# A change to a kernel

A Trainium2 kernel in Tile for eight cores. Each change is traced through the code before it is run; then its result is given, and at the end why.

## The inputs

From the reference program:

~~~python
kernel_name = 'mk_metaformer_d1_conv_nhwc256_f90abe'
~~~

The reference program's inputs, by name, type and shape, before any split over the cores:

~~~text
x: bfloat16 [4, 64, 64, 256]
L0_conv_kernel: bfloat16 [3, 3, 256, 256]
L0_conv_bias: bfloat16 [256]
L0_conv_offset_kernel: bfloat16 [3, 3, 256, 27]
L0_conv_offset_bias: bfloat16 [27]
L0_ffn_router_w: bfloat16 [8, 256]
L0_ffn_w1: bfloat16 [8, 256, 256]
L0_ffn_b1: bfloat16 [8, 256]
L0_ffn_w2: bfloat16 [8, 256, 256]
L0_ffn_b2: bfloat16 [8, 256]
~~~

## The kernel

This version passes the check below.

~~~python
import numpy as np
import concourse.bass as bass
from concourse import mybir
from concourse.libnrt import PhysicalAddress, get_dma_mask_from_physical, logical_to_physical_core_id
from concourse.masks import make_identity
F32 = mybir.dt.float32
BF16 = mybir.dt.bfloat16
FP16 = mybir.dt.float16
I32 = mybir.dt.int32
I16 = mybir.dt.int16
ALU = mybir.AluOpType
ACT = mybir.ActivationFunctionType
AX = mybir.AxisListType
NG = 16
NE = 8
Y_LIM = 4.5
X_LIM = 5.5
def input_shard_spec():
    return {"x": (("core_a", "core_b"), None, None, None)}
def _tables():
    p = np.arange(128)
    c4, r = (p % 64) % 4, p // 64
    k = np.arange(9)
    base = np.zeros((128, 2, 9), np.float32)
    base[:, 0, :] = (r - 0.5)[:, None] + (k // 3 - 1)[None, :]
    base[:, 1, :] = (c4 - 1.5)[:, None] + (k % 3 - 1)[None, :]
    wc = np.zeros((128, 2), np.float32)
    wc[:, 0] = (p % 40) // 4 - 4.5
    wc[:, 1] = 4 * (p // 40) + p % 4 - 5.5
    msk = np.ones((2, 128, 20), np.float32)
    msk[0, :, 0:2] = 0.0
    msk[1, :, 18:20] = 0.0
    org = np.zeros((2, 128, 2, 16), np.float32)
    for hh in range(2):
        org[hh, :, 0, :] = 32 * hh + 2 * np.arange(16)[None, :]
        org[hh, :, 1, :] = (4 * ((p % 64) // 4))[:, None]
    return base, wc, msk, org
def kernel(tc, ins, outs):
    nc = tc.nc
    V, S, T, G, SP = nc.vector, nc.scalar, nc.tensor, nc.gpsimd, nc.sync
    x, out = ins["x"], outs[0]
    pid = nc.partition_id()
    h = pid % 2
    base_np, wc_np, msk_np, org_np = _tables()
    base_d = nc.inline_tensor(base_np, name="t_base")
    wc_d = nc.inline_tensor(wc_np, name="t_wc")
    msk_d = nc.inline_tensor(msk_np, name="t_msk")
    org_d = nc.inline_tensor(org_np, name="t_org")
    from contextlib import ExitStack
    with ExitStack() as st:
        cp = st.enter_context(tc.tile_pool(name="const", bufs=1))
        sp = st.enter_context(tc.tile_pool(name="small", bufs=2))
        dp = st.enter_context(tc.tile_pool(name="dram", bufs=1, space=bass.MemoryType.DRAM))
        pp = st.enter_context(tc.tile_pool(name="psum", bufs=1, space=bass.MemoryType.PSUM))
        wp = st.enter_context(tc.tile_pool(name="work", bufs=2))
        xpad = dp.tile([18, 40, 4, 256], BF16, name="xpad")
        co = dp.tile([NG, 3, 128, 9], FP16, name="co")
        cbd = dp.tile([4, NE * 512], BF16, name="cbd")
        xfull = dp.tile([4096, 256], BF16, name="xfull")
        X = cp.tile([128, 20, 256], BF16, name="X")
        xf = x[0]
        def rows(r0, n):
            return xf[bass.ds(r0, n), :, :].rearrange("(i r) c d -> (r c) i d", r=2)
        SP.dma_start(out=X[:, 0:2, :], in_=rows(28 * h, 4))
        SP.dma_start(out=X[:, 2:6, :], in_=rows(32 * h, 8))
        SP.dma_start(out=X[:, 6:10, :], in_=rows(32 * h + 8, 8))
        SP.dma_start(out=X[:, 10:14, :], in_=rows(32 * h + 16, 8))
        SP.dma_start(out=X[:, 14:18, :], in_=rows(32 * h + 24, 8))
        SP.dma_start(out=X[:, 18:20, :], in_=rows(28 * h + 32, 4))
        msk = cp.tile([128, 20], F32, name="msk")
        S.dma_start(out=msk[:], in_=msk_d[bass.ds(h, 1), :, :].rearrange("o p i -> (o p) i"))
        Wof = cp.tile([128, 18, 27], BF16, name="Wof")
        S.dma_start(out=Wof[:], in_=ins["L0_conv_offset_kernel"].rearrange("a b (h p) f -> p (a b h) f", p=128))
        ob = cp.tile([1, 27], BF16, name="ob")
        S.dma_start(out=ob[:], in_=ins["L0_conv_offset_bias"].rearrange("(o f) -> o f", o=1))
        base = cp.tile([128, 2, 9], F32, name="base")
        S.dma_start(out=base[:], in_=base_d[:, :, :])
        wcs = cp.tile([128, 2], F32, name="wcs")
        S.dma_start(out=wcs[:], in_=wc_d[:, :])
        cb_ = cp.tile([128, 256], BF16, name="cb_")
        S.dma_start(out=cb_[:], in_=ins["L0_conv_bias"].rearrange("(o f) -> o f", o=1).broadcast_to([128, 256]))
        b1r = cp.tile([16, 128], BF16, name="b1r")
        S.dma_start(out=b1r[:], in_=ins["L0_ffn_b1"].rearrange("e (h p) -> (e h) p", p=128))
        b2 = cp.tile([8, 256], BF16, name="b2")
        S.dma_start(out=b2[:], in_=ins["L0_ffn_b2"][:, :])
        rwr = cp.tile([8, 256], BF16, name="rwr")
        S.dma_start(out=rwr[:], in_=ins["L0_ffn_router_w"][:, :])
        ident = cp.tile([128, 128], BF16, name="ident")
        make_identity(nc, ident[:])
        ones = cp.tile([1, 128], BF16, name="ones")
        V.memset(ones[:], 1.0)
        onec = cp.tile([128, 1], BF16, name="onec")
        V.memset(onec[:], 1.0)
        zer = cp.tile([40, 4 * 256], BF16, name="zer")
        V.memset(zer[:], 0.0)
        G.dma_start(out=xpad[0].rearrange("r c d -> r (c d)"), in_=zer[:])
        G.dma_start(out=xpad[17].rearrange("r c d -> r (c d)"), in_=zer[:])
        nwc = cp.tile([128, 2], F32, name="nwc")
        Wc = cp.tile([128, 18, 256], BF16, name="Wc")
        w1 = cp.tile([128, NE, 2, 256], BF16, name="w1")
        w2 = cp.tile([128, NE, 2, 256], BF16, name="w2")
        b1 = cp.tile([128, 16], F32, name="b1")
        rw = cp.tile([128, 2, 8], BF16, name="rw")
        mhalf = cp.tile([128, 8], F32, name="mhalf")
        V.memset(mhalf[:], -0.5)
        def rsqrt_pool(var, n, eps, y):
            ve = sp.tile([128, n], F32, name=f"ve{n}")
            G.tensor_scalar(ve[:], var, eps, None, ALU.add)
            G.tensor_tensor(y, ve[:], mhalf[:, 0:n], ALU.pow)
        def rsqrt(var, n, eps, y):
            ve = sp.tile([128, n], F32, name=f"rs_ve{n}")
            V.tensor_scalar(ve[:], var, eps, None, ALU.add)
            ii = sp.tile([128, n], I32, name=f"rs_i{n}")
            V.tensor_scalar(ii[:], ve[:].bitcast(I32), 1, None, ALU.logical_shift_right)
            V.tensor_scalar(y.bitcast(I32), ii[:], -1.0, float(0x5F3759DF), ALU.mult, ALU.add)
            t = sp.tile([128, n], F32, name=f"rs_t{n}")
            for _ in range(3):
                V.tensor_tensor(t[:], y, y, ALU.mult)
                V.scalar_tensor_tensor(t[:], t[:], -0.5, ve[:], ALU.mult, ALU.mult)
                V.scalar_tensor_tensor(y, t[:], 1.5, y, ALU.add, ALU.mult)
        def layer_norm_tiles(src, dst, n, eps, mask):
            mv = sp.tile([128, n, 2], F32, name=f"mv{n}")
            for i in range(n):
                bs = sp.tile([128, 6], F32, name="bs")
                V.bn_stats(bs[:], src[:, i, :])
                V.bn_aggr(mv[:, i, :], bs[:])
            rstd = sp.tile([128, n], F32, name=f"rstd{n}")
            rsqrt(mv[:, :, 1], n, eps, rstd[:])
            if mask is not None:
                V.tensor_tensor(rstd[:], rstd[:], mask, ALU.mult)
            for i in range(n):
                V.tensor_scalar(dst[:, i, :], src[:, i, :], mv[:, i, 0:1], rstd[:, i:i + 1], ALU.subtract, ALU.mult)
        p1 = tc.tile_pool(name="p1", bufs=1)
        p1s = p1.__enter__()
        xnT = p1s.tile([128, 3, 2, 36, 64], BF16, name="xnT")
        G.memset(xnT[:, 0, :, :, 0:1], 0.0)
        G.memset(xnT[:, 2, :, :, 63:64], 0.0)
        cot = cp.tile([128, NG, 3, 9], FP16, name="cot")
        far = cp.tile([128, 4, 2], F32, name="far")
        xns, pos = {}, {}
        TS = [(0, 5), (5, 10), (10, 15), (15, 20)]
        GS = [(0, 2), (2, 7), (7, 12), (12, 16)]
        mvs, rss, nms = {}, {}, {}
        def a_st(ch):
            t0, t1 = TS[ch]
            n = t1 - t0
            mv = mvs[ch] = sp.tile([128, n, 2], F32, name="mvA")
            bs = sp.tile([128, n, 6], F32, name="bsA")
            for i in range(n):
                V.bn_stats(bs[:, i, :], X[:, t0 + i, :])
            for i in range(n):
                V.bn_aggr(mv[:, i, :], bs[:, i, :])
            rs = rss[ch] = sp.tile([128, n], F32, name="rsA")
            rsqrt_pool(mv[:, :, 1], n, 1e-6, rs[:])
            G.tensor_tensor(rs[:], rs[:], msk[:, t0:t1], ALU.mult)
        def a_xn(ch):
            t0, t1 = TS[ch]
            n, mv, rs = t1 - t0, mvs[ch], rss[ch]
            xn = xns[ch] = p1s.tile([128, n, 256], BF16, name="xn", tag="xn", bufs=3)
            nv = n if ch == 0 else 3
            if nv < n:
                nm = sp.tile([128, n], F32, name="nmA")
                V.scalar_tensor_tensor(nm[:], mv[:, :, 0], -1.0, rs[:], ALU.mult, ALU.mult)
            for i in range(nv):
                V.tensor_scalar(xn[:, i, :], X[:, t0 + i, :], mv[:, i, 0:1], rs[:, i:i + 1], ALU.subtract, ALU.mult)
            for i in range(nv, n):
                S.activation(xn[:, i, :], X[:, t0 + i, :], ACT.Identity, bias=nm[:, i:i + 1], scale=rs[:, i:i + 1])
        def a_xs(ch):
            for i in range(*TS[ch]):
                SP.dma_start(out=xpad[1:17, 2 * i].rearrange("q c d -> q (c d)"), in_=xns[ch][0:64, i - TS[ch][0], :])
        def a_xw(ch):
            for i in range(*TS[ch]):
                G.dma_start(out=xpad[1:17, 2 * i + 1].rearrange("q c d -> q (c d)"), in_=xns[ch][64:128, i - TS[ch][0], :])
        def a_rows(ch):
            tiles = [i for i in range(*TS[ch]) if 1 <= i <= 18]
            return tiles, 2 * tiles[0] - 2, 2 * tiles[-1]
        def a_tp(ch):
            xn = xns[ch]
            tiles, ro, re = a_rows(ch)
            for hh in range(2):
                pt = pp.tile([128, len(tiles), 128], BF16, name="pt", tag="cv", bufs=2)
                for m, i in enumerate(tiles):
                    T.transpose(pt[:, m, :], xn[:, i - TS[ch][0], 128 * hh:128 * hh + 128], ident[:])
                S.copy(xnT[:, 1, hh, ro:re, :], pt[:].rearrange("p n (r c) -> p (n r) c", r=2))
        def a_sh(ch):
            _, ro, re = a_rows(ch)
            for hh in range(2):
                src = xnT[:, 1, hh, ro:re, :]
                V.tensor_copy(xnT[:, 0, hh, ro:re, 1:64], src[:, :, 0:63])
                V.tensor_copy(xnT[:, 2, hh, ro:re, 0:63], src[:, :, 1:64])
        def a_off(ch):
            g0, g1 = GS[ch]
            po = pos[ch] = pp.tile([128, g1 - g0, 27], F32, name="po", tag="ph2", bufs=2)
            for g in range(g0, g1):
                T.matmul(po[:, g - g0, :], lhsT=ones[:], rhs=ob[:], start=True, stop=False)
                n = 0
                for k in range(9):
                    for hh in range(2):
                        n += 1
                        r0 = 2 * g + k // 3 + 1
                        T.matmul(po[:, g - g0, :], lhsT=xnT[:, k % 3, hh, r0:r0 + 2, :], rhs=Wof[:, 2 * k + hh, :],
                                 start=False, stop=(n == 18))
        def a_co(ch):
            g0, g1 = GS[ch]
            m, po = g1 - g0, pos[ch]
            th = sp.tile([128, m, 9], F32, name=f"th{m}")
            S.activation(th[:], po[:, :, 18:27], ACT.Tanh, scale=0.5)
            V.tensor_tensor(cot[:, g0:g1, 0:2, :], po[:, :, 0:18].rearrange("p g (k a) -> p g a k", a=2),
                            base[:].rearrange("p (o a) k -> p o a k", o=1).broadcast_to([128, m, 2, 9]), ALU.add)
            V.tensor_scalar(cot[:, g0:g1, 2, :], th[:], 0.5, 0.5, ALU.mult, ALU.add)
            SP.dma_start(out=co[g0:g1].rearrange("g a p k -> p (g a) k"), in_=cot[:, g0:g1].rearrange("p g a k -> p (g a) k"))
            ab = sp.tile([128, m, 2, 9], FP16, name=f"ab{m}")
            V.tensor_scalar(ab[:].bitcast(I16), cot[:, g0:g1, 0:2, :].bitcast(I16), 0x7FFF, None, ALU.bitwise_and)
            V.tensor_reduce(far[:, ch, :], ab[:].rearrange("p g a k -> p a g k"), axis=AX.XY, op=ALU.max)
        Ss, wins, cobs = {}, {}, {}
        def fetch(g):
            cob = cobs[g] = wp.tile([128, 3, 1152], FP16, name="cob", bufs=5)
            SP.dma_start(out=cob[0:120].rearrange("p a t -> p (a t)"), in_=bass.AP(co.tensor, co[g].offset, [[0, 120], [1, 3456]]))
            win = wins[g] = wp.tile([120, 16, 256], BF16, name="win", bufs=4)
            for d in range(3):
                SP.dma_start(out=win[40 * d:40 * d + 40],
                             in_=xpad[d:d + 16, 2 * g:2 * g + 10].rearrange("q r c d -> (r c) q d"))
        def weights(g):
            cob = cobs[g][0:120]
            S.activation(cob[:, 1], cob[:, 1], ACT.Abs, bias=nwc[0:120, 1:2])
            V.tensor_scalar(cob[:, 0], cob[:, 0, :], wcs[0:120, 0:1], None, ALU.subtract)
            V.tensor_scalar(cob[:, 0].bitcast(I16), cob[:, 0].bitcast(I16), 0x7FFF, None, ALU.bitwise_and)
            V.tensor_scalar(cob[:, 1], cob[:, 1], 1.0, 1.0, ALU.min, ALU.subtract)
            V.tensor_scalar(cob[:, 0], cob[:, 0], 1.0, 1.0, ALU.min, ALU.subtract)
            G.tensor_tensor(cob[:, 0], cob[:, 0], cob[:, 2], ALU.mult)
        def weights2(g):
            cob = cobs[g][0:120]
            V.tensor_tensor(cob[:, 1], cob[:, 1], cob[:, 0], ALU.mult)
            Ss[g] = cob[:, 1].rearrange("p (r j c k) -> p r j c k", r=2, j=16, c=4)
        bils = {}
        def hats(g, fill=lambda: None):
            win, Sv = wins[g], Ss[g]
            bil = bils[g] = wp.tile([128, 2, 9, 128], BF16, name="bil", bufs=2)
            j0 = 0
            for nj in (6, 5, 5):
                for hh in range(2):
                    ph = pp.tile([128, 512], F32, name="ph", bufs=4)
                    ov = ph[:, 0:72 * nj].rearrange("p (k r j c) -> p r j c k", k=9, r=2, j=nj)
                    for jj in range(nj):
                        T.matmul(ov[:, :, jj], lhsT=win[:, j0 + jj, 128 * hh:128 * hh + 128],
                                 rhs=Sv[:, :, j0 + jj], start=True, stop=True)
                    bo = bil[:, hh].rearrange("p k (r q) -> p (k r) q", r=2)[:, :, 4 * j0:4 * (j0 + nj)]
                    src = ph[:, 0:72 * nj].rearrange("p (k q) -> p k q", q=4 * nj)
                    if hh == 1 and j0 < 11:
                        V.tensor_copy(bo, src)
                    else:
                        S.copy(bo, src)
                    if hh == 1 and j0 < 11:
                        fill()
                j0 += nj
        def far_samples():
            with tc.tile_pool(name="slow", bufs=1) as fp, tc.tile_pool(name="slow2", bufs=2) as f2:
                org = fp.tile([128, 2, 16], F32, name="org")
                SP.dma_start(out=org[:], in_=org_d[bass.ds(h, 1)].rearrange("o p a g -> (o p) a g"))
                with tc.For_i(0, 16, 1) as it:
                    xi = f2.tile([128, 2, 256], BF16, name="xi")
                    SP.dma_start(out=xi[:], in_=xf[bass.ds(it * 4, 4), :, :].rearrange("(i r) c d -> (r c) i d", r=2))
                    xo = f2.tile([128, 2, 256], BF16, name="xo")
                    layer_norm_tiles(xi, xo, 2, 1e-6, None)
                    SP.dma_start(out=xfull[bass.ds(it * 256, 256), :].rearrange("(i p) d -> p i d", p=128), in_=xo[:])
                shp = [128, 16, 9]
                ft = lambda nm: fp.tile(shp, F32, name=nm)
                W, inw, pos = [[None] * 2, [None] * 2], [[None] * 2, [None] * 2], [[None] * 2, [None] * 2]
                for a, (sh, lo, hi) in enumerate(((0.5, -4.0, 5.0), (1.5, -4.0, 7.0))):
                    u, f0, tmp = ft(f"u{a}"), ft(f"f{a}"), ft(f"tmp{a}")
                    V.tensor_scalar(u[:], cot[:, :, a, :], 100.0, -100.0, ALU.min, ALU.max)
                    V.tensor_scalar(u[:], u[:], sh, None, ALU.add)
                    V.tensor_scalar(f0[:], u[:], -0.5, None, ALU.add)
                    V.tensor_scalar(f0[:], f0[:], 12582912.0, None, ALU.add)
                    V.tensor_scalar(f0[:], f0[:], -12582912.0, None, ALU.add)
                    for c in range(2):
                        if c:
                            V.tensor_scalar(f0[:], f0[:], 1.0, None, ALU.add)
                        w, iw, ps = ft(f"w{a}{c}"), ft(f"iw{a}{c}"), ft(f"ps{a}{c}")
                        V.tensor_tensor(w[:], u[:], f0[:], ALU.subtract)
                        V.tensor_scalar(tmp[:], w[:], -1.0, None, ALU.mult)
                        V.tensor_tensor(w[:], w[:], tmp[:], ALU.max)
                        V.tensor_scalar(w[:], w[:], -1.0, 1.0, ALU.mult, ALU.add)
                        V.tensor_scalar(w[:], w[:], 0.0, None, ALU.max)
                        V.tensor_scalar(iw[:], f0[:], lo, None, ALU.is_ge)
                        V.tensor_scalar(tmp[:], f0[:], hi, None, ALU.is_le)
                        V.tensor_tensor(iw[:], iw[:], tmp[:], ALU.mult)
                        V.tensor_tensor(ps[:], f0[:], org[:, a, :].rearrange("p (g o) -> p g o", o=1).broadcast_to(shp), ALU.add)
                        V.tensor_scalar(tmp[:], ps[:], 0.0, None, ALU.is_ge)
                        V.tensor_tensor(w[:], w[:], tmp[:], ALU.mult)
                        V.tensor_scalar(tmp[:], ps[:], 63.0, None, ALU.is_le)
                        V.tensor_tensor(w[:], w[:], tmp[:], ALU.mult)
                        V.tensor_scalar(ps[:], ps[:], 0.0, 63.0, ALU.max, ALU.min)
                        W[a][c], inw[a][c], pos[a][c] = w, iw, ps
                wt = fp.tile([128, 16, 36], F32, name="wt")
                ix = fp.tile([128, 16, 36], I32, name="ix")
                tq = ft("tq")
                for cy in range(2):
                    for cx in range(2):
                        sl = slice(9 * (2 * cy + cx), 9 * (2 * cy + cx) + 9)
                        V.tensor_tensor(tq[:], inw[0][cy][:], inw[1][cx][:], ALU.mult)
                        V.tensor_scalar(tq[:], tq[:], -1.0, 1.0, ALU.mult, ALU.add)
                        V.tensor_tensor(tq[:], tq[:], W[0][cy][:], ALU.mult)
                        V.tensor_tensor(tq[:], tq[:], W[1][cx][:], ALU.mult)
                        V.tensor_tensor(wt[:, :, sl], tq[:], cot[:, :, 2, :], ALU.mult)
                        V.scalar_tensor_tensor(tq[:], pos[0][cy][:], 64.0, pos[1][cx][:], ALU.mult, ALU.add)
                        V.tensor_copy(ix[:, :, sl], tq[:])
                with tc.For_i(0, 16, 1) as it:
                    wg = f2.tile([128, 36], F32, name="wg")
                    V.tensor_copy(wg[:], wt[:, bass.ds(it, 1), :].rearrange("p o q -> p (o q)"))
                    ig = f2.tile([128, 36], I32, name="ig")
                    V.tensor_copy(ig[:], ix[:, bass.ds(it, 1), :].rearrange("p o q -> p (o q)"))
                    pc = pp.tile([128, 256], F32, name="pcs", tag="cv", bufs=2)
                    for k in range(9):
                        acc = None
                        for c in range(4):
                            q = 9 * c + k
                            gt = f2.tile([128, 256], BF16, name="gt")
                            G.indirect_dma_start(out=gt[:], out_offset=None, in_=xfull[:, :],
                                                 in_offset=bass.IndirectOffsetOnAxis(ap=ig[:, q:q + 1], axis=0))
                            na = f2.tile([128, 256], F32 if c < 3 else BF16, name="ac" if c < 3 else "acb")
                            if c == 0:
                                V.tensor_scalar(na[:], gt[:], wg[:, q:q + 1], None, ALU.mult)
                            else:
                                V.scalar_tensor_tensor(na[:], gt[:], wg[:, q:q + 1], acc[:], ALU.mult, ALU.add)
                            acc = na
                        ptf = pp.tile([128, 2, 128], BF16, name="ptf", tag="cv", bufs=2)
                        for hh in range(2):
                            T.transpose(ptf[:, hh, :], acc[:, 128 * hh:128 * hh + 128], ident[:])
                        sm = f2.tile([128, 2, 128], BF16, name="sm")
                        V.tensor_copy(sm[:], ptf[:])
                        for hh in range(2):
                            T.matmul(pc[:], lhsT=sm[:, hh, :], rhs=Wc[:, 2 * k + hh, :],
                                     start=(k == 0 and hh == 0), stop=(k == 8 and hh == 1))
                    xg = X[:, bass.ds(it + 2, 1), :].rearrange("p o d -> p (o d)")
                    V.tensor_tensor(xg, xg, pc[:], ALU.add)
        ms = st.enter_context(tc.manual_schedule())
        for k in range(3):
            SP.dma_start(out=Wc[:, 6 * k:6 * k + 6, :], in_=ins["L0_conv_kernel"][k].rearrange("b (h p) f -> p (b h) f", p=128))
        a_st(0)
        a_st(1)
        a_xn(0)
        a_xs(0)
        a_xw(0)
        a_tp(0)
        a_st(2)
        a_xn(1)
        a_xs(1)
        a_xw(1)
        a_tp(1)
        a_sh(0)
        a_off(0)
        a_st(3)
        a_xn(2)
        a_tp(2)
        a_co(0)
        fetch(0)
        fetch(1)
        a_xs(2)
        a_xw(2)
        a_sh(1)
        a_off(1)
        G.tensor_scalar(nwc[:], wcs[:], -1.0, None, ALU.mult)
        a_xn(3)
        a_xs(3)
        a_xw(3)
        a_tp(3)
        a_sh(2)
        a_off(2)
        a_sh(3)
        a_off(3)
        a_co(1)
        fetch(2)
        weights(0)
        a_co(2)
        weights2(0)
        a_co(3)
        fm = sp.tile([128, 2], F32, name="fm")
        V.tensor_reduce(fm[:], far[:].rearrange("p c a -> p a c"), axis=AX.X, op=ALU.max)
        fy = sp.tile([128, 1], F32, name="fy")
        V.tensor_scalar(fy[:], fm[:, 0:1], X_LIM - Y_LIM, None, ALU.add)
        fb = sp.tile([128, 1], BF16, name="fb")
        V.tensor_tensor(fy[:], fy[:], fm[:, 1:2], ALU.max)
        V.tensor_scalar(fb[:], fy[:], X_LIM, None, ALU.is_gt)
        pf = pp.tile([1, 256], F32, name="pf", tag="cv", bufs=2)
        T.matmul(pf[:, 0:1], lhsT=onec[:], rhs=fb[:], start=True, stop=True)
        fi = sp.tile([1, 1], I32, name="fi")
        V.tensor_copy(fi[:], pf[:, 0:1])
        pt = pp.tile([128, 3, 16], BF16, name="ptb", tag="cv", bufs=2)
        T.transpose(pt[:, 0, 0:16], b1r[:], ident[0:16, 0:16])
        T.transpose(pt[:, 1, 0:8], rwr[:, 0:128], ident[0:8, 0:8])
        T.transpose(pt[:, 2, 0:8], rwr[:, 128:256], ident[0:8, 0:8])
        V.tensor_copy(b1[:], pt[:, 0, :])
        V.tensor_copy(rw[:], pt[:, 1:3, 0:8])
        weights(1)
        hats(0)
        fetch(3)
        weights2(1)
        weights(2)
        p1.__exit__(None, None, None)
        flag = nc.values_load(fi[0:1, 0:1], min_val=0, max_val=128)
        with tc.If(flag > 0):
            far_samples()
        mp = st.enter_context(tc.tile_pool(name="moe", bufs=2))
        O = [cp.tile([128, 4, 256], BF16, name=f"O{b}") for b in range(4)]
        EV = dp.tile([NG * 8, 128, 256], BF16, name="EV")
        state, toks = {}, {}
        def conv(g):
            b = g // 4
            if g % 4 == 0:
                state[b] = dict(
                    tokT=mp.tile([128, 2, 512], BF16, name="tokT", bufs=3),
                    lg=sp.tile([128, 4, 8], F32, name="lg"),
                    basef=mp.tile([128, 4, 256], F32, name="basef", bufs=3))
            bil = bils[g]
            pc = pp.tile([128, 256], F32, name="pc", tag="cv", bufs=2)
            for k in range(9):
                for hh in range(2):
                    T.matmul(pc[:], lhsT=bil[:, hh, k, :], rhs=Wc[:, 2 * k + hh, :], start=(k == 0 and hh == 0), stop=(k == 8 and hh == 1))
            return pc
        xbs = {}
        def residual(g):
            xbs[g] = wp.tile([128, 256], F32, name="xb", bufs=3)
            G.tensor_tensor(xbs[g][:], X[:, g + 2, :], cb_[:], ALU.add)
        def ln2(g, pc):
            t = wp.tile([128, 256], F32, name="t", bufs=3)
            V.tensor_tensor(t[:], pc[:], xbs[g][:], ALU.add)
            bs = sp.tile([128, 6], F32, name="bs2")
            mv = sp.tile([128, 2], F32, name="mv2")
            V.bn_stats(bs[:], t[:])
            V.bn_aggr(mv[:], bs[:])
            rstd = sp.tile([128, 1], F32, name="rstdB", bufs=3)
            nm = sp.tile([128, 1], F32, name="nm2", bufs=3)
            nmm = sp.tile([128, 1], F32, name="nmm2")
            G.tensor_scalar(nmm[:], mv[:, 0:1], -1.0, None, ALU.mult)
            rsqrt_pool(mv[:, 1:2], 1, 1e-5, rstd[:])
            G.tensor_tensor(nm[:], nmm[:], rstd[:], ALU.mult)
            lns[g] = t, nm, rstd
        lns = {}
        def ln2b(g):
            t, nm, rstd = lns[g]
            tok = toks[g] = wp.tile([128, 256], BF16, name="tok")
            S.activation(tok[:], t[:], ACT.Identity, bias=nm[:], scale=rstd[:])
            G.tensor_tensor(state[g // 4]["basef"][:, g % 4, :], t[:], tok[:], ALU.add)
        def tr(g):
            s, gb, tok = state[g // 4], g % 4, toks[g]
            pt = pp.tile([128, 2, 128], BF16, name="pt2", tag="cv", bufs=2)
            for hh in range(2):
                T.transpose(pt[:, hh, :], tok[:, 128 * hh:128 * hh + 128], ident[:])
            S.copy(s["tokT"][:, :, 128 * gb:128 * gb + 128], pt[:])
        def logits(g):
            s, gb = state[g // 4], g % 4
            pl = pp.tile([128, 8], F32, name="pl", tag="cv", bufs=2)
            for hh in range(2):
                T.matmul(pl[:], lhsT=s["tokT"][:, hh, 128 * gb:128 * gb + 128], rhs=rw[:, hh, :], start=(hh == 0), stop=(hh == 1))
            V.tensor_copy(s["lg"][:, gb, :], pl[:])
        def router(b):
            s = state[b]
            lg = s["lg"]
            bc = lambda ap: ap.broadcast_to([128, 4, 8])
            m8 = sp.tile([128, 4, 8], F32, name="m8")
            for i in range(4):
                V.max(m8[:, i, :], lg[:, i, :])
            d = sp.tile([128, 4, 8], F32, name="d")
            V.tensor_tensor(d[:], lg[:], bc(m8[:, :, 0:1]), ALU.subtract)
            mk = sp.tile([128, 4, 8], F32, name="mk")
            V.tensor_tensor(mk[:], lg[:], bc(m8[:, :, 1:2]), ALU.is_ge)
            th = sp.tile([128, 4, 8], F32, name="th2")
            S.activation(th[:], d[:], ACT.Tanh, scale=0.5)
            den = sp.tile([128, 4, 8], F32, name="den")
            V.tensor_scalar(den[:], th[:], -1.0, 1.0, ALU.mult, ALU.add)
            V.reciprocal(den[:], den[:])
            V.scalar_tensor_tensor(d[:], th[:], 1.0, den[:], ALU.add, ALU.mult)
            em = sp.tile([128, 4, 8], F32, name="em")
            V.tensor_tensor(em[:], d[:], mk[:], ALU.mult)
            z = sp.tile([128, 4, 1], F32, name="z")
            V.tensor_reduce(z[:, :, 0], d[:], axis=AX.X, op=ALU.add)
            z2 = sp.tile([128, 4, 1], F32, name="z2")
            V.tensor_reduce(z2[:, :, 0], em[:], axis=AX.X, op=ALU.add)
            V.scalar_tensor_tensor(z[:], z[:], 1e-12, z2[:], ALU.mult, ALU.max)
            V.reciprocal(z[:], z[:])
            s["comb"] = sp.tile([128, 4, 8], BF16, name="comb")
            V.tensor_tensor(s["comb"][:], em[:], bc(z[:]), ALU.mult)
        def router2(b):
            s = state[b]
            pt = pp.tile([8, 4, 128], BF16, name="pt3", tag="cv", bufs=2)
            for i in range(4):
                T.transpose(pt[:, i, :], s["comb"][:, i, :], ident[:])
            combT = sp.tile([8, 512], BF16, name="combT")
            V.tensor_copy(combT[:], pt[:].rearrange("p a b -> p (a b)"))
            SP.dma_start(out=cbd[b].rearrange("(e t) -> e t", e=8), in_=combT[:])
            CB = mp.tile([128, NE, 512], BF16, name="CB", bufs=2)
            SP.dma_start(out=CB[:].rearrange("p e t -> p (e t)"), in_=bass.AP(cbd.tensor, cbd[b].offset, [[0, 128], [1, NE * 512]]))
            s["CB"], s["combT"] = CB, combT
        def moe(b):
            s = state[b]
            HS = []
            for e in range(NE):
                hs = mp.tile([128, 2, 512], BF16, name=f"HS{e}", bufs=1)
                HS.append(hs)
                for hh in range(2):
                    ph2 = pp.tile([128, 512], F32, name="ph2", bufs=2)
                    for dd in range(2):
                        T.matmul(ph2[:], lhsT=w1[:, e, dd, 128 * hh:128 * hh + 128], rhs=s["tokT"][:, dd, :], start=(dd == 0), stop=(dd == 1))
                    hg = wp.tile([128, 512], BF16, name="hg", bufs=3)
                    S.activation(hg[:], ph2[:], ACT.Gelu, bias=b1[:, 2 * e + hh:2 * e + hh + 1])
                    V.tensor_tensor(hs[:, hh, :], hg[:], s["CB"][:, e, :], ALU.mult)
                    yield
            for i in range(4):
                py = pp.tile([128, 256], F32, name="py", tag="ph2", bufs=2)
                T.matmul(py[:], lhsT=s["combT"][:, 128 * i:128 * i + 128], rhs=b2[:], start=True, stop=False)
                for e in range(NE):
                    for hh in range(2):
                        T.matmul(py[:], lhsT=HS[e][:, hh, 128 * i:128 * i + 128], rhs=w2[:, e, hh, :], start=False, stop=(e == 7 and hh == 1))
                V.tensor_tensor(O[b][:, i, :], py[:], s["basef"][:, i, :], ALU.add)
                yield
        of = out.rearrange("a b c d -> (a b c d)").rearrange("(g p d) -> g p d", p=128, d=256)
        r0 = pid == 0
        pieces = [(0, 0, 4), (1, 0, 4), (2, 0, 4), (3, 0, 2), (3, 2, 3), (3, 3, 4)]
        with tc.collective(replica_groups=[list(range(8))], shared_outs=[EV[:]], sems=len(pieces)) as cc:
            def send(n):
                b, i0, i1 = pieces[n]
                SP.dma_start(out=of[4 * b + i0:4 * b + i1].rearrange("g p d -> p g d"), in_=O[b][:, i0:i1, :], cond=r0)
                for arm in tc.SwitchCoreId([mybir.EngineType.Pool], n=128):
                    rank = arm.logical % 8
                    if rank == 0:
                        if n == 0:
                            cc.wait_entry_barrier(synchronizes=[EV[:]])
                        cc.wait_inc(cc.sems[n], 3 * 16 + 4 * 8, acquire=[EV[:]])
                        continue
                    dst = logical_to_physical_core_id(arm.logical - rank, arm.node_id_4)
                    pa = PhysicalAddress.from_phys(dst, node_id=arm.node_id_4)
                    g = 16 * rank + 4 * b
                    cc.remote_dma(EV[g + i0:g + i1].rearrange("g p d -> p g d"), O[b][:, i0:i1, :],
                                  remote_sem=cc.sems[n], pid=pa.pnc, routing_id=pa.rid,
                                  dma_engine_mask=get_dma_mask_from_physical(int(arm) % 128, dst))
            def collect(n):
                b, i0, i1 = pieces[n]
                sl = lambda t: t.rearrange("(r g) p d -> r g p d", r=8)[1:8, 4 * b + i0:4 * b + i1].rearrange("r g p d -> r (g p d)")
                SP.dma_start(out=sl(of), in_=sl(EV[:]), cond=r0)
            gens = []
            def fill():
                while gens:
                    try:
                        next(gens[0])
                        return
                    except StopIteration:
                        gens.pop(0)
            sends = {0: 10, 1: 14}
            collects = {0: 12, 1: 16}
            residual(0)
            for g in range(NG + 1):
                if g + 4 < NG:
                    fetch(g + 4)
                if g == 1:
                    SP.dma_start(out=w1[:].rearrange("p e h f -> p (e h) f"), in_=ins["L0_ffn_w1"].rearrange("e (h p) f -> p (e h) f", p=128))
                if g == 3:
                    SP.dma_start(out=w2[:].rearrange("p e h f -> p (e h) f"), in_=ins["L0_ffn_w2"].rearrange("e (h p) f -> p (e h) f", p=128))
                if g + 2 < NG:
                    weights2(g + 2)
                if g in (6, 10, 14):
                    gens.append(moe((g - 6) // 4))
                if g + 1 < NG:
                    hats(g + 1, fill)
                if 1 <= g:
                    ln2b(g - 1)
                if g + 3 < NG:
                    weights(g + 3)
                if g + 1 < NG:
                    residual(g + 1)
                if g < NG:
                    pc = conv(g)
                fill()
                if g >= 1:
                    tr(g - 1)
                if g < NG:
                    ln2(g, pc)
                fill()
                if g % 4 == 1 and g > 1:
                    router2(g // 4 - 1)
                if g >= 1:
                    logits(g - 1)
                if g >= 1 and g % 4 == 0:
                    router(g // 4 - 1)
                fill()
                for n in sends:
                    if sends[n] == g:
                        send(n)
                for n in collects:
                    if collects[n] == g:
                        collect(n)
                fill()
            for _ in range(3):
                fill()
            router2(3)
            while gens:
                fill()
            gens.append(moe(3))
            fill()
            send(2)
            for _ in range(17):
                fill()
            collect(2)
            send(3)
            fill()
            send(4)
            collect(3)
            fill()
            send(5)
            collect(4)
            collect(5)
~~~

## The check

Each version is built for the chip and then run in the instruction-level simulator with its race detector on. The run must end, and the outputs must be finite and agree with the reference within bounds. A version can fail by a data race, a semaphore race, a deadlock, NaN or inf, wrong values, a read of memory that it has not written, or a refusal by the build. The simulator fills memory that was never written with NaN and refuses most reads of bytes that still belong to an earlier tile. Tile gives a tile its slot at its first write; tiles of one tag take their slots in the order in which the code first writes them, while other ready work may be reordered; a deadlock over slots is found when the kernel is built. The race detector takes semaphore waits and drains, with what follows from them, as order. Queue order serves between TensorE's matmuls and transposes, except in the row-tile case below; on another engine it does not order a compute instruction's write after an earlier compute instruction's read, whatever the distance. It also counts as data races, when nothing orders them, two engines on one PSUM bank and 32-partition quadrant, reads included; two matmuls from different row tiles of one tiling mode into one bank and quadrant; and two Pool instructions in which different Q7 cores both read or both write the same 16 partitions, the cores being counted from each operand's start partition. A wait on an engine's compute instruction covers its earlier compute instructions. Most reads of SBUF or PSUM bytes last written under another tensor's name are refused, padding included.

## Change 1, to the kernel above

~~~diff
--- before.py
+++ after.py
@@ -156,7 +156,7 @@
         def a_xn(ch):
             t0, t1 = TS[ch]
             n, mv, rs = t1 - t0, mvs[ch], rss[ch]
-            xn = xns[ch] = p1s.tile([128, n, 256], BF16, name="xn", tag="xn", bufs=3)
+            xn = xns[ch] = p1s.tile([128, n, 256], BF16, name="xn", tag="xn", bufs=4)
             nv = n if ch == 0 else 3
             if nv < n:
                 nm = sp.tile([128, n], F32, name="nmA")
@@ -220,14 +220,14 @@
             for d in range(3):
                 SP.dma_start(out=win[40 * d:40 * d + 40],
                              in_=xpad[d:d + 16, 2 * g:2 * g + 10].rearrange("q r c d -> (r c) q d"))
-        def weights(g):
+        def weights(g, M=G):
             cob = cobs[g][0:120]
             S.activation(cob[:, 1], cob[:, 1], ACT.Abs, bias=nwc[0:120, 1:2])
             V.tensor_scalar(cob[:, 0], cob[:, 0, :], wcs[0:120, 0:1], None, ALU.subtract)
             V.tensor_scalar(cob[:, 0].bitcast(I16), cob[:, 0].bitcast(I16), 0x7FFF, None, ALU.bitwise_and)
             V.tensor_scalar(cob[:, 1], cob[:, 1], 1.0, 1.0, ALU.min, ALU.subtract)
             V.tensor_scalar(cob[:, 0], cob[:, 0], 1.0, 1.0, ALU.min, ALU.subtract)
-            G.tensor_tensor(cob[:, 0], cob[:, 0], cob[:, 2], ALU.mult)
+            M.tensor_tensor(cob[:, 0], cob[:, 0], cob[:, 2], ALU.mult)
         def weights2(g):
             cob = cobs[g][0:120]
             V.tensor_tensor(cob[:, 1], cob[:, 1], cob[:, 0], ALU.mult)
@@ -356,13 +356,11 @@
         a_co(0)
         fetch(0)
         fetch(1)
-        a_xs(2)
         a_xw(2)
         a_sh(1)
         a_off(1)
         G.tensor_scalar(nwc[:], wcs[:], -1.0, None, ALU.mult)
         a_xn(3)
-        a_xs(3)
         a_xw(3)
         a_tp(3)
         a_sh(2)
@@ -371,9 +369,10 @@
         a_off(3)
         a_co(1)
         fetch(2)
-        weights(0)
+        weights(0, V)
+        weights2(0)
         a_co(2)
-        weights2(0)
+        weights(1, V)
         a_co(3)
         fm = sp.tile([128, 2], F32, name="fm")
         V.tensor_reduce(fm[:], far[:].rearrange("p c a -> p a c"), axis=AX.X, op=ALU.max)
@@ -392,11 +391,21 @@
         T.transpose(pt[:, 2, 0:8], rwr[:, 128:256], ident[0:8, 0:8])
         V.tensor_copy(b1[:], pt[:, 0, :])
         V.tensor_copy(rw[:], pt[:, 1:3, 0:8])
-        weights(1)
+        state, toks = {}, {}
+        def conv(g, part):
+            if part == 0:
+                pcs[g] = pp.tile([128, 256], F32, name="pc", tag="cv", bufs=2)
+            for n in (range(10) if part == 0 else range(10, 18)):
+                T.matmul(pcs[g][:], lhsT=bils[g][:, n % 2, n // 2, :], rhs=Wc[:, n, :], start=(n == 0), stop=(n == 17))
+        pcs = {}
+        weights2(1)
         hats(0)
+        conv(0, 0)
+        conv(0, 1)
+        weights(2)
         fetch(3)
-        weights2(1)
-        weights(2)
+        a_xs(2)
+        a_xs(3)
         p1.__exit__(None, None, None)
         flag = nc.values_load(fi[0:1, 0:1], min_val=0, max_val=128)
         with tc.If(flag > 0):
@@ -404,25 +413,17 @@
         mp = st.enter_context(tc.tile_pool(name="moe", bufs=2))
         O = [cp.tile([128, 4, 256], BF16, name=f"O{b}") for b in range(4)]
         EV = dp.tile([NG * 8, 128, 256], BF16, name="EV")
-        state, toks = {}, {}
-        def conv(g):
-            b = g // 4
-            if g % 4 == 0:
-                state[b] = dict(
-                    tokT=mp.tile([128, 2, 512], BF16, name="tokT", bufs=3),
-                    lg=sp.tile([128, 4, 8], F32, name="lg"),
-                    basef=mp.tile([128, 4, 256], F32, name="basef", bufs=3))
-            bil = bils[g]
-            pc = pp.tile([128, 256], F32, name="pc", tag="cv", bufs=2)
-            for k in range(9):
-                for hh in range(2):
-                    T.matmul(pc[:], lhsT=bil[:, hh, k, :], rhs=Wc[:, 2 * k + hh, :], start=(k == 0 and hh == 0), stop=(k == 8 and hh == 1))
-            return pc
+        def begin(b):
+            state[b] = dict(
+                tokT=mp.tile([128, 2, 512], BF16, name="tokT", bufs=3),
+                lg=sp.tile([128, 4, 8], F32, name="lg"),
+                basef=mp.tile([128, 4, 256], F32, name="basef", bufs=3))
         xbs = {}
         def residual(g):
             xbs[g] = wp.tile([128, 256], F32, name="xb", bufs=3)
             G.tensor_tensor(xbs[g][:], X[:, g + 2, :], cb_[:], ALU.add)
-        def ln2(g, pc):
+        def ln2(g):
+            pc = pcs[g]
             t = wp.tile([128, 256], F32, name="t", bufs=3)
             V.tensor_tensor(t[:], pc[:], xbs[g][:], ALU.add)
             bs = sp.tile([128, 6], F32, name="bs2")
@@ -548,7 +549,6 @@
                         gens.pop(0)
             sends = {0: 10, 1: 14}
             collects = {0: 12, 1: 16}
-            residual(0)
             for g in range(NG + 1):
                 if g + 4 < NG:
                     fetch(g + 4)
@@ -556,30 +556,34 @@
                     SP.dma_start(out=w1[:].rearrange("p e h f -> p (e h) f"), in_=ins["L0_ffn_w1"].rearrange("e (h p) f -> p (e h) f", p=128))
                 if g == 3:
                     SP.dma_start(out=w2[:].rearrange("p e h f -> p (e h) f"), in_=ins["L0_ffn_w2"].rearrange("e (h p) f -> p (e h) f", p=128))
+                if g % 4 == 0 and g < NG:
+                    begin(g // 4)
                 if g + 2 < NG:
                     weights2(g + 2)
                 if g in (6, 10, 14):
                     gens.append(moe((g - 6) // 4))
                 if g + 1 < NG:
                     hats(g + 1, fill)
+                if g + 3 < NG:
+                    weights(g + 3)
                 if 1 <= g:
                     ln2b(g - 1)
-                if g + 3 < NG:
-                    weights(g + 3)
-                if g + 1 < NG:
-                    residual(g + 1)
                 if g < NG:
-                    pc = conv(g)
+                    residual(g)
+                if 0 < g < NG:
+                    conv(g, 0)
+                if g >= 1:
+                    tr(g - 1)
+                if 0 < g < NG:
+                    conv(g, 1)
+                if g < NG:
+                    ln2(g)
                 fill()
                 if g >= 1:
-                    tr(g - 1)
-                if g < NG:
-                    ln2(g, pc)
+                    logits(g - 1)
                 fill()
                 if g % 4 == 1 and g > 1:
                     router2(g // 4 - 1)
-                if g >= 1:
-                    logits(g - 1)
                 if g >= 1 and g % 4 == 0:
                     router(g // 4 - 1)
                 fill()
~~~

### Trace

1. Hunks, in order.
 - `a_xn`: tag `xn` goes from `bufs=3` to `bufs=4`.
 - `weights(g, M=G)`: the last multiply's engine becomes a parameter.
 - Preamble: `a_xs(2)` and `a_xs(3)` leave their places. They write even rows of DRAM `xpad` from `xns[2]`, `xns[3]`.
 - `weights(0, V)`, `weights2(0)` and `weights(1, V)` move around `a_co(2)`, touching `cob` slots.
 - `conv(g, part)` moves up, with PSUM tiles in the dict `pcs`, tag `cv`, `bufs=2`. `conv(0, 0)` and `conv(0, 1)` now run before the `tc.If`. `weights(2)`, `fetch(3)`, `a_xs(2)` and `a_xs(3)` follow.
 - `begin(b)` takes over the creation of `state`; `ln2(g)` reads `pcs[g]`.
 - Main loop: `residual(0)` goes; `residual(g)` runs in trip g; conv is split around `tr(g-1)`; `logits` moves ahead of `router2`.

2. `xn` slots and space. Each slot is 5·256·2 = 2560 bytes per partition. Four chunks need four slots, so all of `xns[0..3]` live at once, which the late `a_xs` needs. `p1` is then `xnT` 27648 + 10240 = 37888 bytes. It exits before `moe` opens with `tokT` 6144, `basef` 12288, `CB` 16384 and `HS` 16384, 51200 in all. The later phase stays the larger one. The growth sets no new peak.

3. Does any fetch read an `xpad` row before the late `a_xs` writes it? `fetch(g)` reads rows `2 * g:2 * g + 10`. `fetch(3)` reads rows 6 to 15, which are tiles 3 to 7, in chunks 0 and 1. `a_xs(2)` starts at tile 10, row 20. The first fetch that touches row 20 is `fetch(6)` (rows 12 to 21), in trip g=2, after the write in code order, and Tile tracks the tile `xpad`. The sources `xns[2]` and `xns[3]` are last read before `p1.__exit__`. No unwritten row is read.

4. `weights` with M=V: inputs `cob[:, 0]` and `cob[:, 2]` both start at partition 0 of SBUF in FP16, legal on VectorE. `nwc` is written by `G.tensor_scalar(nwc[:], ...)` before `weights(0, V)`. `cobs[0]` and `cobs[1]` were fetched after `a_co(0)`, which covers groups 0 and 1. `fetch(2)` follows `a_co(1)`, and `fetch(3)` follows `a_co(3)`. `weights2(1)` precedes its reader `hats(1)`, in trip 0. `weights(2)` precedes `weights2(2)` in trip 0, and `weights(3)` in trip 0 precedes `weights2(3)` in trip 1. Each chain has its producer first.

5. `cob` and `win` slots: before the loop `cob` holds groups 0 to 3 of 5 slots. `fetch(4)` takes the fifth. `fetch(5)` in trip 1 needs `cob` 0, whose last reader is `hats(0)`, already issued. `win` has 4: `fetch(4)` needs `win` 0, also finished with `hats(0)`. `bil` has 2: `hats(1)` takes the second, and `hats(2)` in trip 1 reuses that of group 0, read by the early conv. These rings turn without a cycle.

6. The conv split: `bils[g][:, n % 2, n // 2, :]` with `Wc[:, n, :]`, n = 2k+hh, is the old order 0 to 17, `start` at 0 and `stop` at 17. `tr(g-1)` intervenes with its own `cv` tile in another bank, so its bit clearing does not reach the open group. The Trainium skill's PSUM page confines a clear to the bank × quadrants written. Sums stay the same.

7. `cv` slots in the loop, trip 5: `conv(5, 0)` takes one slot, `pt2` the other; `S.copy` frees `pt2`, and `conv(5, 1)` writes the first slot again. `ln2(5)` frees it. `pl` and later `pt3` find a slot. Trip 16 has only `tr(15)` and `logits(15)`. Two slots suffice here.

8. What of `cv` at the `tc.If`? Before it: `pf` is freed by `V.tensor_copy(fi[:], pf[:, 0:1])`, `ptb` by the copies into `b1` and `rw`. Then `conv(0, 0)` first-writes `pcs[0]`, one of two slots. Its only reader is `V.tensor_tensor(t[:], pc[:], xbs[g][:], ALU.add)` in `ln2(0)`, in trip 0 of the main loop, after the If. So that slot is held for the whole of `far_samples`.

9. `far_samples` uses the same tag in the same pool: `pc = pp.tile([128, 256], F32, name="pcs", tag="cv", bufs=2)` and, per k, `ptf = pp.tile([128, 2, 128], BF16, name="ptf", tag="cv", bufs=2)`. First writes run by hand with one free slot:
 - k=0: `T.transpose(ptf[...])` takes the free slot; `V.tensor_copy(sm[:], ptf[:])` releases it.
 - k=0: `T.matmul(pc[:], ...)` with `start` takes that slot. It stays held until `V.tensor_tensor(xg, xg, pc[:], ALU.add)` after k=8.
 - k=1: the new `ptf` needs a slot. One belongs to the far `pc`, whose release needs the k=8 matmul, itself behind this transpose. The other belongs to group 0's `pc`, whose release needs `ln2(0)`, after the If.
 Both releases lie behind the waiting instruction.

10. Could something free a slot? The If is scheduled as one unit, so `ln2(0)` cannot be pulled into it, and `ms = st.enter_context(tc.manual_schedule())` is in force with `ln2(0)` later in code. PSUM itself is full: `cv` 2, `ph` 4, `ph2` 2, making all 8 banks. Before the change no `cv` tile was live across the If, because `conv(0)` came in trip 0, so `far_samples` had both slots. The branch is part of the built program whatever the runtime flag is, so the slot cycle is met when slots are assigned.

11. Remaining places. `begin(0)` in trip 0 precedes `ln2b(0)` in trip 1; `begin(1)` at g=4 leaves `state[0]` in place for `ln2b(3)`, with two `lg` slots. `residual(g)` writes `xbs[g]` before `ln2(g)`, and after any far correction of X. `logits(g-1)` follows `tr(g-1)`, and `router` follows `logits`. Nothing fails there.

12. Weighing: the moved reads, the new V multiply and the split accumulation all close. The one fault is the `cv` tile of group 0 held across `far_samples`, which itself needs two `cv` slots. It is certain on every schedule and is met at build time, before any simulated run. The forecast is a deadlock over PSUM slots.

Verdict before the run: it deadlocks (chance of passing: 4 in 100).

### Result

The version deadlocked.

~~~text
concourse.bass_interp.DeadlockException: Deadlock detected!
Tile ptf_1073 (needed by I-865, BassTileConditionalBlock from kernel.py::411) is waiting for a slot of tag 'cv' of pool 'psum' (bufs=2); only 1 of that tag's slots is held (by pc_809), but this control-flow block can't start until as many are free as its body uses.
If the tiles on a line above must be live at the same time, raise bufs= for their tag or give some of them another tag.
Core 0, ins I-1331, BassTilePoolBoundary (alloc boundary of pool moe) from kernel.py::413 deadlocked waiting for instruction I-1329, BassTilePoolBoundary (release boundary of pool slow2) from kernel.py::257 to complete in instruction I-1331
Core 0, ins I-1331, BassTilePoolBoundary (alloc boundary of pool moe) from kernel.py::413 deadlocked waiting for instruction I-1330, BassTilePoolBoundary (release boundary of pool slow) from kernel.py::257 to complete in instruction I-1331
Core 0, ins I-1340, InstRemoteDMABroadcastHostgenTriggerAnt from kernel.py::521 deadlocked waiting for instruction I-865, BassTileConditionalBlock from kernel.py::411 to start in instruction I-1340
Core 0, ins I-1341, InstRegisterAlu from kernel.py::521 deadlocked waiting for instruction I-1340, InstRemoteDMABroadcastHostgenTriggerAnt from kernel.py::521 to start in instruction I-1341
Core 0, ins I-1343, InstDMACopy from kernel.py::218 deadlocked waiting for instruction I-865, BassTileConditionalBlock from kernel.py::411 to start in instruction I-1343
Core 0, ins I-1345, InstDMACopy from kernel.py::221 deadlocked waiting for instruction I-1343, InstDMACopy from kernel.py::218 to start in instruction I-1345
Core 0, ins I-1346, InstDMACopy from kernel.py::221 deadlocked waiting for instruction I-1345, InstDMACopy from kernel.py::221 to start in instruction I-1346
Core 0, ins I-1347, InstDMACopy from kernel.py::221 deadlocked waiting for instruction I-1346, InstDMACopy from kernel.py::221 to start in instruction I-1347
[cut]
~~~

## Trying a fix

Step 9 found it: `pc_809` is the early group 0 tile, `ptf_1073` the branch's transpose, and I-865 the conditional block waiting on `cv`. The printed later lines wait behind it; the list is cut. Moving both branch PSUM tiles to idle `ph2` keeps the early conv.

~~~diff
--- before.py
+++ after.py
@@ -311,5 +311,5 @@
                     ig = f2.tile([128, 36], I32, name="ig")
                     V.tensor_copy(ig[:], ix[:, bass.ds(it, 1), :].rearrange("p o q -> p (o q)"))
-                    pc = pp.tile([128, 256], F32, name="pcs", tag="cv", bufs=2)
+                    pc = pp.tile([128, 256], F32, name="pcs", tag="ph2", bufs=2)
                     for k in range(9):
                         acc = None
@@ -325,5 +325,5 @@
                                 V.scalar_tensor_tensor(na[:], gt[:], wg[:, q:q + 1], acc[:], ALU.mult, ALU.add)
                             acc = na
-                        ptf = pp.tile([128, 2, 128], BF16, name="ptf", tag="cv", bufs=2)
+                        ptf = pp.tile([128, 2, 128], BF16, name="ptf", tag="ph2", bufs=2)
                         for hh in range(2):
                             T.transpose(ptf[:, hh, :], acc[:, 128 * hh:128 * hh + 128], ident[:])
~~~

The branch now asks for no `cv` slot, so group 0's sum may stay live across it. Its two `ph2` slots are free: the last `po` is read in `a_co(3)`, and `moe` starts later. The larger branch tile takes 1024 of a 2048-byte bank, and PSUM stays at 8 banks. The remaining risk is a fault hidden so far in the reordered loop or the late `a_xs`; the trace gives little reason for one. Chance of passing: 89 in 100.

The patched version passed the check.

The pass confirms that the block can start with group 0's sum live across it; the patched version was not run on a chip. The patch cures the slot cycle and gives up no printed part of the change. The branch now asks for both `ph2` slots, which are idle there. Moving the early conv behind the If would also mend it, at the cost of its early place. Neither hunk was run alone.

## Why change 1 failed

The deciding rule comes from the message: the block "can't start until as many are free as its body uses". The far `pc` stays live while the next `ptf` is written, so the body needs two slots of its tag, and the slot that is held is released only behind the block.

In the kernel before the change, `conv(0)` ran in trip 0, after the If, so no `cv` tile was live across it.

On a chip. The build stops while the instructions are being ordered, so no program exists and nothing reaches a chip.

The trace in hindsight. Steps 8 and 9 decided it.

Step 9 places the stop too late: "k=1: the new `ptf` needs a slot". By the message the whole block I-865 never starts, so no trip of k is reached; the demand of two against one free is the same. Step 2 says that the late `a_xs` needs all of `xns[0..3]` live at once. It reads only `xns[2]` and `xns[3]`, and with three slots `xns[3]` would take the slot of `xns[0]`, whose last reader is in code before `a_xn(3)`. The fourth slot is not needed for it. The other recounted figures hold: 37888 and 51200 bytes, `fetch(6)` as first reader of row 20, and 2 + 4 + 2 = 8 banks.

The patched version keeps the moved `a_xs`, the split conv and the V multiply, so its pass agrees with what steps 3, 4, 6 and 7 concluded.

To carry over. When a tile's first write moves ahead of a `tc.If` while its last read stays behind it, count that tag's free slots against all that the block's body uses, since here the block starts only when that many are free.
